# State-space scan layer with causal convolution, plus top-two routed experts

A Trainium2 kernel in raw Bass, and a series of changes to it. Each change is traced through the code, then its result is given.

The kernel runs 8 sequences of 1024 tokens through a projection, a four-tap causal convolution and a chunked state scan, and sends each token through two of eight experts. Each sequence has two 512-column groups of four chunks; `group_act` keeps two groups in `act` by parity, and during the first group's set-up six of the nine routing views `te` lie in the other half of `act`. The tensor engine projects and multiplies into PSUM banks, the scalar engine copies out, applies the first tap and the activations, the vector engine adds the other taps and the per-token products, and gpsimd scatters rows. Counting semaphores such as `proj_ps`, `tap0_done` and `taps_done` order the engines, and many thresholds are computed from the group, tile or chunk number.

## The inputs

The reference program's inputs, by name, type and shape:

~~~text
L0_attn_x: float32 [8, 1024, 128]
L0_attn_ln_w: float32 [128]
L0_attn_ln_b: float32 [128]
L0_attn_W_in: float32 [772, 128]
L0_attn_conv_w: float32 [512, 4]
L0_attn_conv_b: float32 [512]
L0_attn_dt_bias: float32 [4]
L0_attn_A_log: float32 [4]
L0_attn_D: float32 [4]
L0_attn_rms_w: float32 [256]
L0_attn_W_out: float32 [128, 256]
L0_ffn_kernel_router_DE: float32 [128, 8]
L0_ffn_kernel_gating_EDF: float32 [8, 128, 256]
L0_ffn_kernel_up_EDF: float32 [8, 128, 256]
L0_ffn_kernel_down_EFD: float32 [8, 256, 128]
~~~

## The kernel

This version passes the check below. Parts that the changes do not touch are left out, as marked.

~~~python
from contextlib import ExitStack
import concourse.bass as bass
from concourse import mybir
F32 = mybir.dt.float32
F32R = mybir.dt.float32r
BF16 = mybir.dt.bfloat16
I32 = mybir.dt.int32
ALU = mybir.AluOpType
ACT = mybir.ActivationFunctionType
AX = mybir.AxisListType.X
P = 128
NB, SEQ, D = 8, 1024, 128
NT = NB * SEQ // P
NH, HD = 4, 64
DI = NH * HD
NS = 128
CONV = DI + 2 * NS
TAPS = 4
PADW = 4
SW = SEQ + PADW
GT = 512
GC = GT // P
NG = NB * SEQ // GT
SC = SEQ // P
NCT = CONV // P
NAT = NCT + DI // P
XT0, BT, CT, ZT0 = 0, 2, 3, 4
ORDER = (BT, CT, XT0, XT0 + 1, ZT0, ZT0 + 1)
HALO = TAPS - 1
E, F = 8, 256
K = 2
ROUTE = E + NH
PS = 2 * P
MP = K * NT * P // PS + E
ROW = D + 4
R = 4
TURN0, TURN1 = 2, MP // R
EPS = 1e-5
EXP_FLOOR = -104.0
MASKED = -1.0e30
def program(nc, x, ln_w, ln_b, w_in_t, w_dt, conv_w, conv_b, dt_bias, a_log, d_skip, rms_w, w_out_t,
            router, gate_w, up_w, down_w, out):
    ctx = ExitStack()
    with ctx:
        def sb(name, shape, dt=F32):
            return ctx.enter_context(nc.sbuf_tensor(name, shape, dt))
        def sem(name):
            return ctx.enter_context(nc.semaphore(name))
        bank = [ctx.enter_context(nc.psum_tensor(f"bank{i}", [P, 512], F32)) for i in range(8)]
        slots_d = nc.dram_tensor("slots_d", (MP * PS, ROW), F32, kind="Internal").ap()
        moe_d = nc.dram_tensor("moe_d", (K * NT * P, D), F32, kind="Internal").ap()
        cs_d = nc.dram_tensor("cs_d", (2, NT * NH * P), F32, kind="Internal").ap()
        ncs_d = nc.dram_tensor("ncs_d", (2 * NH, NT, P), F32, kind="Internal").ap()
        x_sb = sb("x_sb", [P, NT, D])
        xw_hi = sb("xw_hi", [P, NB * SW], F32R)
        xw_lo = sb("xw_lo", [P, NB * SW], F32R)
        act = sb("act", [P, 2 * NAT * GT])
        raw = sb("raw", [P, NAT * GT])
        w_hi = sb("w_hi", [P, DI + CONV], F32R)
        w_lo = sb("w_lo", [P, DI + CONV], F32R)
# ... lines 61 to 78 left out
        wdt_sb = sb("wdt_sb", [P, NH])
        proj_b = sb("proj_b", [P, NAT])
        stats = sb("stats", [P, NT, 6])
        tok = sb("tok", [P, 11, NT])
# ... lines 83 to 108 left out
        slot_st = sb("slot_st", [P, R, K], I32)
        w_ln = act[:, 0:DI + CONV]
        w_raw, wo_raw = act[:, 2048:2816], act[:, 2816:3072].rearrange("p (j d) -> p j d", j=2)
        proj = raw[:, 0:NCT * (HALO + GT)].rearrange("p (i n) -> p i n", i=NCT)
        route_sb = raw[:, 2064:2064 + NT * ROUTE].rearrange("p (t c) -> p t c", c=ROUTE)
        xn2 = [m_sb[:, u, :] for u in range(2)]
        xt_g = [l_sb[:, u, :] for u in range(2)]
        te = [v.rearrange("p (t e) -> p t e", e=E) for v in
              [act[:, 3072 + i * 512:3072 + (i + 1) * 512] for i in range(6)]
              + [m_sb[:, 0, :], m_sb[:, 1, :], xde[:, :, :].rearrange("p a n -> p (a n)")]]
        th = [act[:, i * 256:(i + 1) * 256].rearrange("p (t h) -> p t h", h=NH) for i in range(6)]
        tv = [small[:, i * NT:(i + 1) * NT] for i in range(10)]
        oh_b = small[:, 640:896].bitcast(BF16).rearrange("p (t e) -> p t e", e=E)
# ... lines 122 to 133 left out
        ht = [raw[:, (2 * R + u * 4) * P:(2 * R + u * 4 + 4) * P] for u in range(2)]
        gu_raw = [raw[:, i * 1024:(i + 1) * 1024] for i in range(3)] + [act[:, 0:1024]]
        gu_hi, gu_lo = xw_hi[:, 0:E * 2 * F], xw_lo[:, 0:E * 2 * F]
        dn_sb = act[:, 1024:1024 + 2 * E * D]
        x_again = [act[:, 3072 + r * D:3072 + (r + 1) * D] for r in range(R)]
        y_ch = [[t[:, o + c * 1024:o + (c + 1) * 1024].rearrange("p (t d) -> p t d", d=D) for c in range(K)]
                for t, o in ((act, 0), (act, 2048), (act, 4096), (raw, 0))]
        ld_w, ld_moe_w, ld_moe_w2, st_zero, st_cs, st_out = (sem(n) for n in (
            "ld_w", "ld_moe_w", "ld_moe_w2", "st_zero", "st_cs", "st_out"))
# ... lines 143 to 174 left out
        def by_head(t):
            return t.rearrange("p (h c) -> p h c", h=NH)
        def tile_ix(nn):
            return bass.ds(nn, 1)
        def per_head(t, nn):
            return t[:, tile_ix(nn), :].rearrange("p a h -> p (a h)").unsqueeze(2).broadcast_to([P, NH, HD])
        block = ctx.enter_context(nc.Block())
        def over_sequences(eng, body):
            body(0)
            with eng.Fori(1, NB - 1) as b:
                body(b)
            body(NB - 1)
        def over_pairs(eng, stages, beside=()):
            def turn(m, checked):
                for r in range(R):
                    for fn, lag in stages:
                        if not checked or 0 <= m * R + r - lag < MP:
                            fn(m + (r - lag) // R, (r - lag) % R)
                    if not checked:
                        for fn in beside:
                            fn(m - TURN0, r)
            lags = [lag for _, lag in stages]
            assert (TURN1 - TURN0) * R == NT and 0 <= min(lags) and max(lags) <= R
            for m in range(TURN0):
                turn(m, True)
            with eng.Fori(TURN0, TURN1) as m:
                turn(m, False)
            for m in range(TURN1, -(-(MP + max(lags)) // R)):
                turn(m, True)
        def is_first(m):
            return isinstance(m, int) and m <= 0
        def is_last(b):
            return isinstance(b, int) and b == NB - 1
        def group_act(g):
            return act[:, (g % 2) * NAT * GT:(g % 2 + 1) * NAT * GT].rearrange("p (t n) -> p t n", n=GT)
        def in_group(j):
            return slice((j % GC) * P, (j % GC + 1) * P)
        @block.sync
        def _(sp):
            for i in range(8):
                sp.dma_start(x_sb[:, 8 * i:8 * i + 8, :], x[:, 8 * i:8 * i + 8, :]).then_inc(ld_x[i], 16)
            for dst, src in ((cols[:, 0:1], ln_w), (cols[:, 1:2], ln_b), (cols[:, 2:6], conv_b), (cols[:, 6:8], d_skip),
                             (cols[:, 8:10], rms_w), (w_raw, w_in_t), (wdt_sb[:, :], w_dt), (rdt_w[:, 0:E], router),
                             (wo_raw, w_out_t), (dtb_in, dt_bias.broadcast_to([P, NH])),
                             (alog_in, a_log.broadcast_to([P, NH])), (taps[:, :, :], conv_w)):
                sp.dma_start(dst, src).then_inc(ld_w, 16)
            sp.wait_ge(consts, 1)
            for i in range(8):
                n = MP * PS // P // 8
                sp.dma_start(slots_d[i * n * P:(i + 1) * n * P, :].rearrange("(t p) c -> p t c", p=P),
                             rows[:, 0, 0, :].unsqueeze(1).broadcast_to([P, n, ROW])).then_inc(st_zero, 16)
            sp.wait_ge(csp_done, 4)
            for hl in range(2):
                sp.dma_start(cs_d[hl].rearrange("(k p l) -> p k l", p=P, l=P),
                             csp[:, hl, :, :].bitcast(F32)).then_inc(st_cs, 16)
                for k in range(2):
                    nt = NT // 2
                    for h in range(NH):
                        sp.dma_start(ncs_d[hl * NH + h, k * nt:(k + 1) * nt, :],
                                     csp[h:P:NH, 2 + hl, k, :].bitcast(F32)).then_inc(st_cs, 16)
# ... lines 235 to 246 left out
            def gate_up_load(dst, e, n, signal):
                for g, w in enumerate((gate_w, up_w)):
                    sp.dma_start(dst.rearrange("p (e g f) -> p e g f", e=n, g=2)[:, :, g, :],
                                 w[e:e + n].rearrange("e d f -> d e f")).then_inc(signal, 16)
            sp.wait_ge(taps_done, NG * NCT * HALO)
            gate_up_load(raw[:, 0:3072], 0, 6, ld_moe_w)
            sp.wait_ge(gate_done, NT - GC)
            gate_up_load(act[:, 0:1024], 6, 2, ld_moe_w2)
            sp.dma_start(dn_sb.rearrange("p (j d) -> p j d", d=D),
                         down_w.rearrange("e (j p) d -> p (e j) d", p=P)).then_inc(ld_moe_w2, 16)
# ... lines 257 to 259 left out
            def slot_load(m, r):
                if not is_first(m):
                    sp.wait_ge(id_done, (m - 1) * R + r + 1)
                sp.dma_start(rows[:, r, :, :], slots_d[bass.ds((m * R + r) * PS, PS), :]
                             .rearrange("(p c) v -> p c v", c=2)).then_inc(ld_slot[r], 16)
            def load_again(m, r):
                sp.wait_ge(place_free, m * R + r + 1)
                sp.dma_start(x_again[r], x[:, tile_ix(m * R + r), :].rearrange("p a d -> p (a d)"))\
                    .then_inc(ld_again[r], 16)
            sp.sem_inc(place_free, R)
            over_pairs(sp, [(slot_load, 0)], [load_again])
            for r in range(R):
                sp.wait_ge(st_moe[r], 16 * 2 * MP // R)
            for k in range(8):
                if k >= 4:
                    sp.wait_ge(total_done, k - 3)
                for c in range(K):
                    sp.dma_start(y_ch[k % 4][c],
                                 moe_d[(c * NT + 8 * k) * P:(c * NT + 8 * k + 8) * P, :]
                                 .rearrange("(t p) d -> p t d", p=P)).then_inc(ld_sum[k], 16)
            for k in range(8):
                sp.wait_ge(total_done, k + 1)
                sp.dma_start(out[:, 8 * k:8 * k + 8, :], x_sb[:, 8 * k:8 * k + 8, :]).then_inc(st_out, 16)
            sp.wait_ge(st_out, 16 * 8)
        @block.gpsimd
        def _(pool):
            n = [0]
            def chain(ins):
                n[0] += 1
                ins.then_inc(pool_chain, 1)
                pool.wait_ge(pool_chain, n[0])
            chain(pool.memset(rows[:, :, :, :], 0.0))
            chain(pool.iota(tokid[:, 0:1], pattern=[[0, 1]], base=K * NT * P, channel_multiplier=1))
            pool.tensor_copy(rows[:, 0, 0, D:D + 1], tokid[:, 0:1]).then_inc(consts, 1)
            for t, v in ((ident, 0.0), (upper, 1.0), (strict_b, 1.0), (mask_b, 0.0)):
                chain(pool.memset(t[:, :], v))
            pool.memset(warm[:, 0:1], 0.0)
            pool.memset(ones[:, :], 1.0)
            chain(pool.memset(ones_b[:, :], 1.0))
            chain(pool.affine_select(out=ident[:, :], in_=ident[:, :], compare_op=ALU.not_equal, fill=1.0, base=0,
                                     pattern=[[-1, P]], channel_multiplier=1))
            chain(pool.affine_select(out=upper[:, :], in_=upper[:, :], compare_op=ALU.is_ge, fill=0.0, base=0,
                                     pattern=[[1, P]], channel_multiplier=-1))
            chain(pool.affine_select(out=strict_b[:, :], in_=strict_b[:, :], compare_op=ALU.is_ge, fill=0.0, base=-1,
                                     pattern=[[1, P]], channel_multiplier=-1))
            chain(pool.affine_select(out=mask_b[:, :], in_=mask_b[:, :], compare_op=ALU.is_ge, fill=MASKED, base=0,
                                     pattern=[[1, P]], channel_multiplier=-1))
# ... lines 307 to 319 left out
            def inputs_to_end(nn, u):
                pool.wait_ge(xdt_done, nn + 1)
                nc.gpsimd.tensor_tensor(by_head(xde[:, u, :]), by_head(xdt[:, u, :]), per_head(e_end, nn),
                                        ALU.mult).then_inc(xde_done, 1)
# ... lines 324 to 337 left out
            def scatter(r, c):
                nc.gpsimd.indirect_dma_start(
                    out=slots_d, out_offset=bass.IndirectOffsetOnAxis(ap=slot_st[:, r, c:c + 1], axis=0),
                    in_=rows[:, r, c, :], in_offset=None).then_inc(scat[r], 16)
            def sequence(b):
                for j in range(SC):
                    nn = b * SC + j
                    if j:
                        pool.wait_ge(state_done, nn)
                        nc.gpsimd.tensor_tensor(by_head(state_k[:, :]), by_head(state[:, :]),
                                                per_head(e_tot, nn), ALU.mult).then_inc(keep_done, 1)
                    prepare_rows(b, j)
                    scatter(j % R, 0)
                    if not (is_last(b) and j == SC - 1):
                        inputs_to_end(nn + 1, (j + 1) % 2)
                    scatter(j % R, 1)
            inputs_to_end(0, 0)
            over_sequences(pool, sequence)
            def moe_scatter(m, r):
                pool.wait_ge(id_done, m * R + r + 1)
                pool.wait_ge(ym_done, m * R + r + 1)
                pool.sem_inc(scatters, 1)
                for c in range(2):
                    nc.gpsimd.indirect_dma_start(
                        out=moe_d, out_offset=bass.IndirectOffsetOnAxis(ap=slot_st[:, r, c:c + 1], axis=0),
                        in_=ym[r][:, c * D:(c + 1) * D], in_offset=None,
                        bounds_check=K * NT * P - 1, oob_is_err=False).then_inc(st_moe[r], 16)
            over_pairs(pool, [(moe_scatter, 0)])
            for k in range(7):
                pool.wait_ge(ld_sum[k], 32)
                nc.gpsimd.tensor_tensor(y_ch[k % 4][0], y_ch[k % 4][0], y_ch[k % 4][1], ALU.add).then_inc(moe_sum, 1)
        @block.scalar
        def _(act_e):
            A = nc.scalar.activation
            n = [0]
            def chain(ins):
                n[0] += 1
                ins.then_inc(act_chain, 1)
                act_e.wait_ge(act_chain, n[0])
            act_e.wait_ge(var_done, 1)
            A(t_b, t_a, ACT.Sqrt).then_inc(sq_r1, 1)
            act_e.wait_ge(q_done, 1)
            A(sq2, q_in, ACT.Sqrt).then_inc(sq_q, 1)
            act_e.wait_ge(ld_w, 16 * 12)
            A(a_pos, alog_in, ACT.Exp).then_inc(a_exp, 1)
            act_e.wait_ge(w_ln_done, 1)
            A(w_hi[:, :], w_ln, ACT.Copy).then_inc(w_hi_done, 1)
            for i in range(2):
                A(wo_sb[:, i, :], wo_raw[:, i, :], ACT.Copy, scale=rms_c[:, i:i + 1]).then_inc(w_hi_done, 1)
            def group(it):
                for u in range(2):
                    g = it * 2 + u
                    act_e.wait_ge(a_tp, g + 1)
                    if not is_first(it):
# ... lines 392 to 407 left out
            def keep_proj(g6, i, par):
                act_e.wait_ge(proj_ps, g6 + i + 1)
                t = ORDER[i]
                A(proj[:, t, HALO:] if t < NCT else group_act(par)[:, t, :], bank[0][:, :], ACT.Identity,
                  bias=proj_b[:, t:t + 1]).then_inc(proj_done, 1)
            def tap0(g6, i, par):
                act_e.wait_ge(proj_done, g6 + i + 1)
                t = ORDER[i]
                A(group_act(par)[:, t, :], proj[:, t, HALO:], ACT.Identity, bias=cb_c[:, t:t + 1],
                  scale=taps[:, t, HALO:]).then_inc(tap0_done, 1)
            def halo(g, par, pair):
                t = slice(BT, CT + 1) if pair == 0 else slice(XT0, XT0 + 2)
                src = proj[:, t, GT:] if par else xw_hi[:, 0:HALO].bitcast(F32).unsqueeze(1).broadcast_to([P, 2, HALO])
                A(proj[:, t, 0:HALO], src, ACT.Copy).then_inc(halo_done, 1)
                act_e.wait_ge(halo_done, g * 2 + pair + 1)
            def silu(g, par):
                A(warm[:, 2:3], warm[:, 0:1], ACT.Silu)
                act_e.wait_ge(taps_done, (g + 1) * NCT * HALO)
                act_e.wait_ge(proj_done, (g + 1) * NAT)
                conv, gate = (act[:, (par * NAT + t) * GT:(par * NAT + t + n) * GT]
                              for t, n in ((0, NCT), (NCT, NAT - NCT)))
                tiles = conv.rearrange("p (t n) -> p t n", t=NCT)
                A(tiles[:, :, 0:P], tiles[:, :, 0:P], ACT.Silu).then_inc(silu_done, 1)
                A(tiles[:, :, P:], tiles[:, :, P:], ACT.Silu).then_inc(silu_done, 1)
                A(gate, gate, ACT.Silu).then_inc(gate_silu, 1)
                A(warm[:, 1:2], warm[:, 0:1], ACT.Exp)
            def decays(nn, u):
                act_e.wait_ge(dd_done, nn + 1)
                A(l_sb[:, u, :], bank[2][:, :], ACT.Exp).then_inc(l_done, 1)
            act_e.wait_ge(e_done, 3)
            halo(0, 0, 0)
            halo(0, 0, 1)
            for i in range(NAT):
                keep_proj(0, i, 0)
                if i < NCT:
                    tap0(0, i, 0)
            act_e.wait_ge(gap_done, 1)
            A(te[3], te[1], ACT.Exp).then_inc(gap_exp, 1)
            act_e.wait_ge(top2_done, 1)
            A(tv[4], tv[3], ACT.Exp).then_inc(top2_exp, 1)
            silu(0, 0)
            decays(0, 0)
            halo(1, 1, 0)
            keep_proj(NAT, 0, 1)
            act_e.wait_ge(dp_done, 1)
            A(tv[7], tv[6], ACT.Exp).then_inc(dp_exp, 1)
            act_e.wait_ge(norm_done, 2)
            act_e.wait_ge(st_zero, 16 * 8)
            act_e.wait_ge(slots_done, 1)
            tap0(NAT, 0, 1)
            def row(nn, r, uses):
                act_e.wait_ge(norm_done, 2)
                if uses is not None:
                    act_e.wait_ge(scat[r], 16 * K * uses)
                t = tile_ix(nn)
                A(rows[:, r, 0, 0:D], x_sb[:, t, :].rearrange("p a d -> p (a d)"), ACT.Identity,
                  bias=nmr1[:, t], scale=r1[:, t]).then_inc(xn_done, 1)
            def keep_out(nn):
                act_e.wait_ge(norm_done, 2)
                act_e.wait_ge(o_done, nn + 1)
                act_e.wait_ge(xn_done, nn + 1)
                A(x_sb[:, tile_ix(nn), :].rearrange("p a d -> p (a d)"), bank[7][:, 0:D], ACT.Copy)
                A(ssq[:, tile_ix(nn)], bank[7][:, D:D + 1], ACT.Copy).then_inc(o_kept, 1)
            def square(nn, u):
                act_e.wait_ge(gate_done, nn + 1)
                A(sq[:, u, :], yg[:, u, :], ACT.Square).then_inc(sq_done, 1)
            def sequence(b):
                first, last = is_first(b), is_last(b)
                for j in range(SC):
                    nn, q, g = b * SC + j, j % GC, j // GC
                    more = not (last and g == 1)
                    nxt, g6 = b * 2 + g + 1, (b * 2 + g + 1) * NAT
                    if q < 3 and not (first and j < 4):
                        keep_out(nn - 4)
                    if q < 3:
                        decays(nn + 1, (j + 1) % 2)
                    row(nn, j % R, None if first and j < R else b * 2 + j // R)
                    if more and q == 0:
                        halo(nxt, 1 - g, 1)
                        keep_proj(g6, 1, 1 - g)
                        if not (first and j < 1):
                            act_e.wait_ge(mid_done, nn)
                        tap0(g6, 1, 1 - g)
                    if more and q == 1:
                        keep_proj(g6, 3, 1 - g)
                    if more and q == 2:
                        keep_proj(g6, 5, 1 - g)
                    if not (first and j < 2):
                        square(nn - 2, j % 2)
                    if more and q == 0:
                        keep_proj(g6, 2, 1 - g)
                    if more and q == 1:
                        tap0(g6, 2, 1 - g)
                        tap0(g6, 3, 1 - g)
                        keep_proj(g6, 4, 1 - g)
                    if q == 2:
                        if not last:
                            act_e.wait_ge(taps_done, nxt * NCT * HALO + 2 * HALO)
                            halo(nxt + 1, g, 0)
                            keep_proj(g6 + NAT, 0, g)
                            act_e.wait_ge(front_done, nn + 2)
                            tap0(g6 + NAT, 0, g)
                        if not (first and j < 4):
                            keep_out(nn - 3)
                        if more:
                            decays(nn + 2, j % 2)
                            silu(nxt, 1 - g)
                    if last and g == 1 and q:
                        weights_high(q - 1)
            def weights_high(i):
# ... lines 518 to 532 left out
            def silu_pair(m, r):
                act_e.wait_ge(gu_done, m * R + r + 1)
                for c in range(2):
                    a = A(l_sb[:, r % 2, c * F:(c + 1) * F], bank[2 + 2 * (r % 2) + c][:, 0:F], ACT.Silu)
                a.then_inc(silu_m, 1)
            def hidden_keep(m, r):
                act_e.wait_ge(ht_done, m * R + r + 1)
                A(ht[r % 2], bank[6][:, :], ACT.Copy).then_inc(hts_done, 1)
            def y_keep(m, r):
                if isinstance(m, int) and m * R + r == MP - 1:
                    act_e.wait_ge(id_done, MP)
                act_e.wait_ge(out_done, m * R + r + 1)
                A(ym[r], bank[1 + 6 * (r % 2)][:, 0:2 * D], ACT.Copy).then_inc(ym_done, 1)
# ... lines 546 to 552 left out
        def _(pe):
# ... lines 554 to 575 left out
            mm(bank[7][:, 0:NH], lnb_b[:, :], wdt_sb[:, :], start=True, stop=True)
            for t in range(NAT):
                c = slice(DI + t * P, DI + (t + 1) * P) if t < NCT else slice((t - NCT) * P, (t - NCT + 1) * P)
                m = mm(bank[7][:, NH + t:NH + t + 1], w_raw[:, c], lnb_c, start=True, stop=True)
# ... lines 580 to 600 left out
            pe.wait_ge(a_lo, NG)
            def project(b, half, g6, i):
                if not (isinstance(g6, int) and g6 + i < 1):
                    pe.wait_ge(proj_done, g6 + i)
                t = ORDER[i]
                c = slice(DI + t * P, DI + (t + 1) * P) if t < NCT else slice((t - NCT) * P, (t - NCT + 1) * P)
                for a, (w, v) in enumerate(((w_hi, xw_hi), (w_hi, xw_lo), (w_lo, xw_hi))):
                    m = mm(bank[0][:, :], w[:, c], v[:, bass.ds(b * SW + PADW + half * GT, GT)], start=(a == 0),
                           stop=(a == 2))
                m.then_inc(proj_ps, 1)
            def exponents(b, j):
                nn, pr, o = b * SC + j, (j // 2) % 2, j % 2
                pe.wait_ge(ld_dd[pr], 32 * (b * 2 + j // 4 + 1))
                if not (is_first(b) and j < 1):
                    pe.wait_ge(l_done, nn)
                mm(bank[2][:, :], dd_l[:, pr, o, :], dd_r[:, pr, o * NH * P:(o + 1) * NH * P], start=True, stop=False)
                mm(bank[2][:, :], ident_b[:, :], mask_b[:, :].unsqueeze(1).broadcast_to([P, NH, P]),
                   start=False, stop=True).then_inc(dd_done, 1)
            def front(b, j):
                if j % GC < 2:
                    pe.wait_ge(silu_done, (b * 2 + j // GC) * 2 + j % GC + 1)
                ab, cs, fb = group_act(j // GC), in_group(j), bank[3 + j % 2]
                mm(fb[:, 0:P], ab[:, BT, cs], ab[:, CT, cs], start=True, stop=True)
                for i, t in enumerate((XT0, XT0 + 1, BT)):
                    tp = nc.tensor.transpose(fb[:, (i + 1) * P:(i + 2) * P], ab[:, t, cs], ident[:, :])
                tp.then_inc(front_done, 1)
            def middle(b, j):
                nn, u = b * SC + j, j % 2
                if is_first(b) and j < 1:
                    pe.wait_ge(m_done, 1)
                else:
                    pe.wait_ge(y_done, nn)
                pe.wait_ge(xde_done, nn + 1)
                for h in range(NH):
                    mm(bank[5][:, h * HD:(h + 1) * HD], m_sb[:, u, h * P:(h + 1) * P],
                       xdt[:, u, h * HD:(h + 1) * HD], start=True, stop=True)
                if j:
                    mm(bank[5][:, DI:2 * DI], group_act(j // GC)[:, CT, in_group(j)], state[:, :], start=True, stop=True)
                mm(bank[6][:, 0:DI], b_sb[:, u, :], xde[:, u, :], start=True, stop=True).then_inc(mid_done, 1)
            def turn_y(nn, u, early):
                pe.wait_ge(y_done, nn + 1)
                if not early:
                    pe.wait_ge(skip_done, nn)
                for c in range(2):
                    tp = nc.tensor.transpose(bank[1][:, c * P:(c + 1) * P], y_sb[:, u, c * P:(c + 1) * P], ident[:, :])
                tp.then_inc(yt_done, 1)
            def project_out(nn, u, early):
                pe.wait_ge(sq_done, nn + 1)
                if not early:
                    pe.wait_ge(o_kept, nn)
                for c in range(2):
                    mm(bank[7][:, 0:D], yg[:, u, c * P:(c + 1) * P], wo_sb[:, c, :], start=(c == 0), stop=(c == 1))
                for c in range(2):
                    m = mm(bank[7][:, D:D + 1], sq[:, u, c * P:(c + 1) * P], ones[:, 0:1], start=(c == 0),
                           stop=(c == 1))
                m.then_inc(o_done, 1)
            pe.wait_ge(e_done, 2)
            pe.wait_ge(csp_done, 4)
            for i in range(NAT):
                project(0, 0, 0, i)
            pe.wait_ge(oh_done, 1)
            ohf = oh_b.rearrange("p t e -> p (t e)")
            mm(bank[4][:, :], strict_b[:, :], ohf, start=True, stop=True)
            mm(bank[5][:, :], ones_b[:, :], ohf, start=True, stop=True).then_inc(rank_ps, 1)
            exponents(0, 0)
            front(0, 0)
            project(0, 1, NAT, 0)
            pe.wait_ge(slots_done, 1)
            def sequence(b):
                first, last = is_first(b), is_last(b)
                for j in range(SC):
                    nn, q, g = b * SC + j, j % GC, j // GC
                    ahead = not (last and j == SC - 1)
                    more = not (last and g == 1) and q < 3
                    nxt = (b if g == 0 else b + 1), 1 - g, (b * 2 + g + 1) * NAT
                    if q < 3:
                        exponents(b, j + 1)
                        front(b, j + 1)
                    if more:
                        project(*nxt, 2 * q + 1)
                    if not (first and j < 3):
                        project_out(nn - 3, (j - 3) % 2, first and j < 4)
                    if ahead and q == 3:
                        front(b, j + 1)
                    middle(b, j)
                    if not (first and j < 1):
                        turn_y(nn - 1, (j - 1) % 2, first and j < 2)
                    if more and q < 2:
                        project(*nxt, 2 * q + 2)
                    if q == 2 and not last:
                        project(b + 1, g, (b * 2 + g + 2) * NAT, 0)
                    if q == 2 and not (last and g == 1):
                        exponents(b, j + 2)
            over_sequences(pe, sequence)
            project_out(NT - 3, (NT - 3) % 2, False)
            turn_y(NT - 1, (NT - 1) % 2, False)
            project_out(NT - 2, (NT - 2) % 2, False)
            project_out(NT - 1, (NT - 1) % 2, False)
            pe.wait_ge(o_kept, NT)
            pe.wait_ge(gu_lo_done, 1)
            pe.wait_ge(eid_done, 1)
            def expert(m, r):
                return pe.value_load(eid[0:1, bass.ds(m * R + r, 1)], min_val=0, max_val=E - 1)
            def gate_up(m, r):
# ... lines 705 to 716 left out
            def turn_h(m, r):
                pe.wait_ge(h_done, m * R + r + 1)
                if not (is_first(m) and r < 1):
                    pe.wait_ge(hts_done, m * R + r)
                for i in range(4):
                    tp = nc.tensor.transpose(bank[6][:, i * P:(i + 1) * P], m_sb[:, r % 2, i * P:(i + 1) * P],
                                             ident[:, :])
                tp.then_inc(ht_done, 1)
            def down(m, r):
                ex = expert(m, r)
                pe.wait_ge(hts_done, m * R + r + 1)
                if not (is_first(m) and r < 2):
                    pe.wait_ge(ym_done, m * R + r - 1)
                for c in range(2):
                    for f in range(2):
                        o = mm(bank[1 + 6 * (r % 2)][:, c * D:(c + 1) * D], ht[r % 2][:, (2 * c + f) * P:(2 * c + f + 1) * P],
                               dn_sb[:, bass.ds(ex * (2 * D) + f * D, D)], start=(f == 0), stop=(f == 1))
                o.then_inc(out_done, 1)
            over_pairs(pe, [(gate_up, 1), (turn_x, 0), (turn_h, 2), (down, 3)])
        @block.vector
        def _(dve):
            V = nc.vector
            n = [0]
            def chain(ins):
                n[0] += 1
                ins.then_inc(dve_chain, 1)
                dve.wait_ge(dve_chain, n[0])
            for t in (xw_hi, xw_lo):
                V.memset(t[:, :].rearrange("p (b s) -> p b s", b=NB)[:, :, 0:PADW].bitcast(F32), 0.0)
            V.memset(dd_l[:, :, :, :].bitcast(F32), 1.0)
            for t in range(NT):
                if t % 8 == 0:
                    dve.wait_ge(ld_x[t // 8], 16)
                st = V.bn_stats(stats[:, t, :], x_sb[:, t, :])
            chain(st)
            me, mo, ve, vo = (stats[:, :, i] for i in (1, 4, 2, 5))
            chain(V.tensor_tensor(mean, me, mo, ALU.add))
            chain(V.tensor_scalar(nm, mean, -0.5, None, ALU.mult))
            chain(V.tensor_tensor(t_a, me, mo, ALU.subtract))
            chain(V.tensor_tensor(t_a, t_a, t_a, ALU.mult))
            chain(V.tensor_tensor(var, ve, vo, ALU.add))
            chain(V.scalar_tensor_tensor(out=var, in0=t_a, scalar=float(D // 4), in1=var, op0=ALU.mult, op1=ALU.add))
# ... lines 759 to 787 left out
            dve.wait_ge(dtb_ps, 1)
            V.tensor_copy(proj_b[:, :], bank[7][:, NH:NH + NAT])
            chain(V.tensor_tensor(dtb, dtb_in, bank[7][:, 0:NH], ALU.add))
            dve.wait_ge(w_hi_done, 3)
            chain(V.tensor_tensor(w_lo[:, :], w_ln, w_hi[:, :].bitcast(F32), ALU.subtract))
            dve.wait_ge(consts, 2)
            for i in range(2):
                for a in range(2):
                    last = V.tensor_copy(dd_r[0:8, i, a * NH * P:(a + 1) * NH * P], ddr0[0:8, :])
            last.then_inc(wdve_done, 1)
            V.tensor_copy(rev, rev_i)
            V.tensor_copy(iota_f, iota_r)
# ... lines 800 to 817 left out
            def over_tok(c):
                return c.unsqueeze(1).broadcast_to([P, NT, NH])
# ... lines 820 to 851 left out
            V.tensor_scalar(nlo, lo.bitcast(F32), -1.0, None, ALU.mult).then_inc(csp_done, 1)
            def other_taps(g, par, lo, hi):
                for n_ in range(lo, hi):
                    i, k = divmod(n_, HALO)
                    t = ORDER[i]
                    if k:
                        dve.wait_ge(taps_done, g * NCT * HALO + n_)
                    else:
                        dve.wait_ge(tap0_done, g * NCT + i + 1)
                    V.scalar_tensor_tensor(out=group_act(par)[:, t, :], in0=proj[:, t, k:k + GT],
                                           scalar=taps[:, t, k:k + 1], in1=group_act(par)[:, t, :],
                                           op0=ALU.mult, op1=ALU.add).then_inc(taps_done, 1)
            def over_e(c):
                return c.unsqueeze(2).broadcast_to([P, NT, E])
            def over_t(c):
                return c.unsqueeze(1).broadcast_to([P, NT, E])
# ... lines 868 to 884 left out
            V.tensor_tensor(oh_b, oh0, oh1, ALU.add).then_inc(oh_done, 1)
            other_taps(0, 0, 0, NCT * HALO)
            dve.wait_ge(gap_exp, 1)
            chain(V.tensor_reduce(tv[0], ex, AX, ALU.add))
# ... lines 889 to 901 left out
            incl = src
            chain(V.tensor_tensor(pos, incl, bank[4][:, :].rearrange("p (t e) -> p t e", e=E), ALU.add))
            chain(V.tensor_tensor(pos, pos, cnt, ALU.subtract))
            chain(V.tensor_scalar(cnt_i, incl[:, NT - 1, :], float(PS - 1), None, ALU.add))
            chain(V.tensor_scalar(cnt_i, cnt_i, PS.bit_length() - 1, None, ALU.arith_shift_right))
            chain(V.tensor_copy(ntl, cnt_i))
            chain(V.memset(base, 0.0))
            for e in range(1, E):
                chain(V.tensor_tensor(base[:, e:e + 1], base[:, e - 1:e], ntl[:, e - 1:e], ALU.add))
            chain(V.tensor_scalar(base_s, base, float(PS), None, ALU.mult))
            chain(V.tensor_tensor(pos, pos, over_t(base_s), ALU.add))
            for c, oh in enumerate((oh0, oh1)):
                chain(V.tensor_tensor(pick, oh, pos, ALU.mult))
                chain(V.tensor_reduce(tv[8], pick, AX, ALU.add))
                chain(V.tensor_copy(slot_i[:, :, c], tv[8]))
            dve.wait_ge(dp_exp, 1)
            chain(V.tensor_scalar(tv[8], tv[7], 1.0, None, ALU.add))
            chain(V.reciprocal(tv[9], tv[8]))
            chain(V.tensor_tensor(meta[:, :, 1, 1], tv[7], tv[9], ALU.mult))
            V.tensor_copy(meta[:, :, 0, 1], tv[9]).then_inc(slots_done, 1)
            dve.wait_ge(e_done, 3)
            def by_token(b, j, fill):
                nn, u = b * SC + j, j % 2
                fb = bank[3 + u]
                dve.wait_ge(front_done, nn + 1)
                V.tensor_tensor(by_head(xdt[:, u, :]), by_head(fb[:, P:P + DI]), per_head(dts, nn),
                                ALU.mult).then_inc(xdt_done, 1)
                V.tensor_copy(b_sb[:, u, :], fb[:, 3 * P:4 * P]).then_inc(b_done, 1)
                fill()
                dve.wait_ge(l_done, nn + 1)
                V.tensor_tensor(m_sb[:, u, :].rearrange("p (h l) -> p h l", h=NH),
                                l_sb[:, u, :].rearrange("p (h l) -> p h l", h=NH),
                                fb[:, 0:P].unsqueeze(1).broadcast_to([P, NH, P]), ALU.mult).then_inc(m_done, 1)
            def outputs(b, j):
                nn, u, later = b * SC + j, j % 2, b * (SC - 1) + j
                dve.wait_ge(mid_done, nn + 1)
                if j:
                    if not (is_first(b) and j == 1):
                        dve.wait_ge(y_done, nn)
                    V.tensor_tensor(by_head(yo_sb[:, :]), by_head(bank[5][:, DI:2 * DI]), per_head(e_cs, nn),
                                    ALU.mult).then_inc(yo_done, 1)
                    dve.wait_ge(keep_done, later)
                    V.tensor_tensor(state[:, :], state_k[:, :], bank[6][:, 0:DI], ALU.add).then_inc(state_done, 1)
                    dve.wait_ge(yo_done, later)
                    V.tensor_tensor(y_sb[:, u, :], yo_sb[:, :], bank[5][:, 0:DI], ALU.add).then_inc(y_done, 1)
                else:
                    V.tensor_copy(state[:, :], bank[6][:, 0:DI]).then_inc(state_done, 1)
                    V.tensor_copy(y_sb[:, u, :], bank[5][:, 0:DI]).then_inc(y_done, 1)
# ... lines 950 to 953 left out
                                                 in1=eid_f[0:1, :], op0=ALU.is_ge, op1=ALU.add))
                V.tensor_copy(eid[:, :], eid_f[0:1, :]).then_inc(eid_done, 1)
            def skip(nn, j):
                ab, cs = group_act(j // GC), in_group(j)
                dve.wait_ge(yt_done, nn + 1)
                if not (isinstance(nn, int) and nn < 1):
                    dve.wait_ge(gate_done, nn)
                for c in range(2):
                    sk = V.scalar_tensor_tensor(out=yd_sb[:, c * P:(c + 1) * P], in0=ab[:, XT0 + c, cs],
                                                scalar=ds_c[:, c:c + 1], in1=bank[1][:, c * P:(c + 1) * P],
                                                op0=ALU.mult, op1=ALU.add)
                sk.then_inc(skip_done, 1)
            def gate(nn, j, group):
                ab, cs, u = group_act(j // GC), in_group(j), j % 2
                dve.wait_ge(skip_done, nn + 1)
                if j % GC == 0:
                    dve.wait_ge(gate_silu, group + 1)
                V.tensor_tensor(yg[:, u, :].rearrange("p (c l) -> p c l", c=2),
                                yd_sb[:, :].rearrange("p (c l) -> p c l", c=2), ab[:, ZT0:ZT0 + 2, cs],
                                ALU.mult).then_inc(gate_done, 1)
            FILL = (((0, 0), (0, 0), (0, 0), (3, 5)),
                    ((5, 6), (0, 0), (0, 0), (6, 8)),
                    ((8, 9), (9, 10), (10, 11), (11, 12)),
                    ((0, 0), (0, 1), (1, 2), (2, 3)))
            by_token(0, 0, lambda: None)
            other_taps(1, 1, 0, HALO)
            def sequence(b):
                first, last = is_first(b), is_last(b)
                for j in range(SC):
                    nn, q, g = b * SC + j, j % GC, j // GC
                    def fill(place):
                        if q == 3 and not last:
                            other_taps(b * 2 + g + 2, g, *FILL[q][place])
                        if q < 3 and not (last and g == 1):
                            other_taps(b * 2 + g + 1, 1 - g, *FILL[q][place])
                    if j:
                        outputs(b, j - 1)
                    elif not first:
                        outputs(b - 1, SC - 1)
                    if not (first and j < 2):
                        skip(nn - 2, (j - 2) % SC)
                    fill(0)
                    if not (first and j < 2):
                        gate(nn - 2, (j - 2) % SC, b * 2 + (j - 2) // GC)
                    fill(1)
                    if not (last and j == SC - 1):
                        by_token(b, j + 1, lambda: fill(2))
                    fill(3)
                    if first and j == 3:
                        pair_experts()
                    if last and g == 1 and q:
                        weights_low(q - 1)
            def weights_low(i):
                dve.wait_ge(gu_hi_done, i + 1)
# ... lines 1008 to 1030 left out
            def destination(m, r):
                if not is_first(m):
                    dve.wait_ge(st_moe[r], 16 * 2 * m)
                V.tensor_copy(slot_st[:, r, :], rows[:, r, :, D]).then_inc(id_done, 1)
# ... lines 1035 to 1058 left out
def kernel(**inputs):
# ... lines 1060 to 1085 left out
    for name, v in arrays.items():
        v = np.ascontiguousarray(v)
        feeds[f"in_{name}"] = v
        args.append(nc.dram_tensor(f"in_{name}", v.shape, mybir.dt.from_np(v.dtype), kind="ExternalInput").ap())
    args.append(nc.dram_tensor("out_0", (P, NT, D), F32, kind="ExternalOutput").ap())
# ... lines 1091 to 1095 left out
~~~

## The check

Each version is built for the chip and then run in the instruction-level simulator with its race detector on. The run must end, and the outputs must be finite and agree with the reference within bounds. A version can fail by a data race (a PSUM bank conflict among them), a semaphore race, a deadlock, NaN or inf, wrong values, a read of memory that it has not written, or a refusal by the build. The simulator fills memory that was never written with NaN and refuses most reads of bytes that still belong to an earlier tile.

## Change 1, to the kernel above

~~~diff
--- before.py
+++ after.py
@@ -35,6 +35,7 @@
 ROW = D + 4
 R = 4
 TURN0, TURN1 = 2, MP // R
+HEAD = {"act": 123, "dve": 167, "pool": 179, "sp": 0}
 EPS = 1e-5
 EXP_FLOOR = -104.0
 MASKED = -1.0e30
@@ -211,6 +212,7 @@
             return slice((j % GC) * P, (j % GC + 1) * P)
         @block.sync
         def _(sp):
+            sp.addr_align(256, offset=HEAD["sp"], max_nops=0)
             for i in range(8):
                 sp.dma_start(x_sb[:, 8 * i:8 * i + 8, :], x[:, 8 * i:8 * i + 8, :]).then_inc(ld_x[i], 16)
             for dst, src in ((cols[:, 0:1], ln_w), (cols[:, 1:2], ln_b), (cols[:, 2:6], conv_b), (cols[:, 6:8], d_skip),
@@ -283,6 +285,7 @@
             sp.wait_ge(st_out, 16 * 8)
         @block.gpsimd
         def _(pool):
+            pool.addr_align(256, offset=HEAD["pool"], max_nops=0)
             n = [0]
             def chain(ins):
                 n[0] += 1
@@ -368,6 +371,7 @@
                 nc.gpsimd.tensor_tensor(y_ch[k % 4][0], y_ch[k % 4][0], y_ch[k % 4][1], ALU.add).then_inc(moe_sum, 1)
         @block.scalar
         def _(act_e):
+            act_e.addr_align(256, offset=HEAD["act"], max_nops=0)
             A = nc.scalar.activation
             n = [0]
             def chain(ins):
@@ -664,7 +668,6 @@
             mm(bank[5][:, :], ones_b[:, :], ohf, start=True, stop=True).then_inc(rank_ps, 1)
             exponents(0, 0)
             front(0, 0)
-            project(0, 1, NAT, 0)
             pe.wait_ge(slots_done, 1)
             def sequence(b):
                 first, last = is_first(b), is_last(b)
@@ -673,15 +676,14 @@
                     ahead = not (last and j == SC - 1)
                     more = not (last and g == 1) and q < 3
                     nxt = (b if g == 0 else b + 1), 1 - g, (b * 2 + g + 1) * NAT
-                    if q < 3:
+                    if ahead:
                         exponents(b, j + 1)
+                    if ahead and q < 3:
                         front(b, j + 1)
                     if more:
-                        project(*nxt, 2 * q + 1)
+                        project(*nxt, 2 * q)
                     if not (first and j < 3):
                         project_out(nn - 3, (j - 3) % 2, first and j < 4)
-                    if ahead and q == 3:
-                        front(b, j + 1)
                     middle(b, j)
                     if not (first and j < 1):
                         turn_y(nn - 1, (j - 1) % 2, first and j < 2)
@@ -735,6 +737,7 @@
             over_pairs(pe, [(gate_up, 1), (turn_x, 0), (turn_h, 2), (down, 3)])
         @block.vector
         def _(dve):
+            dve.addr_align(256, offset=HEAD["dve"], max_nops=0)
             V = nc.vector
             n = [0]
             def chain(ins):
~~~

The change adds `addr_align` to four engines, removes the tensor engine's early `project(0, 1, NAT, 0)` and the `q == 3` call of `front`, widens `exponents`, and renumbers one in-loop `project`. Two things are to be checked: whether `proj_ps` can reach what `keep_proj(NAT, 0, 1)` awaits before `slots_done`, and whether every chunk and `ORDER` index still gets exactly one `front`, `exponents` and `project`.

`keep_proj(NAT, 0, 1)` waits for `proj_ps` at `g6 + i + 1`, which is 7. Each `project` call adds one through `m.then_inc(proj_ps, 1)`. Ahead of `pe.wait_ge(slots_done, 1)` the only `project` calls of the tensor engine are now `project(0, 0, 0, i)` for six values of `i`, so the count stands at 6, and the next call lies in `sequence`, behind that wait. `slots_done` is raised by `V.tensor_copy(meta[:, :, 0, 1], tv[9])`, which stands behind `dve.wait_ge(dp_exp, 1)`. `dp_exp` is raised by `A(tv[7], tv[6], ACT.Exp)`, which the scalar engine issues after `keep_proj(NAT, 0, 1)`. Scalar waits for tensor, tensor for vector and vector for scalar, so none of the three moves.

In the loop, `front(b, j + 1)` is no longer called at `q == 3`, so chunks 4 and 8 have none. `exponents` runs twice for those chunks, once under `if ahead:` and once as `exponents(b, j + 2)`. `project` gets indices 2 and 4 twice, 0 twice from group 2 on, and 1, 3 and 5 never. This second fault is not met, because the loop stands behind the closed circle.

Verdict: it deadlocks.

Result: the version deadlocked.

~~~text
DeadlockException: Deadlock detected!
simulate(): machine quiescent with 11 timeline(s) still parked — deadlock:
  Core 0: ACT waits for PE, PE waits for DVE, DVE waits for ACT.
  The program has branches, so an instruction said to be still to come may never run.
  Core 0: ACT is stuck at I-1284 (Activation, kernel.py:415): proj_ps (Sem183) is 6 and must be >= 7. PE I-2391 (Matmult, kernel.py:612) would add 1, but comes 9 instructions after I-2380, where PE is stuck; 28 more instructions would add to it.
  Core 0: PE is stuck at I-2380 (EventSemaphore, just before kernel.py:620): slots_done (Sem181) is 0 and must be >= 1. DVE I-4577 (TensorCopy, kernel.py:924) would add 1, but comes 3 instructions after I-4571, where DVE is stuck.
[cut]
~~~

## Change 2, to the kernel above

This one passes the check and is taken as given; a later change starts from it.

~~~diff
--- before.py
+++ after.py
@@ -35,6 +35,7 @@
 ROW = D + 4
 R = 4
 TURN0, TURN1 = 2, MP // R
+HEAD = {"act": 123, "dve": 167, "pool": 179, "sp": 0}
 EPS = 1e-5
 EXP_FLOOR = -104.0
 MASKED = -1.0e30
@@ -211,6 +212,7 @@
             return slice((j % GC) * P, (j % GC + 1) * P)
         @block.sync
         def _(sp):
+            sp.addr_align(256, offset=HEAD["sp"], max_nops=0)
             for i in range(8):
                 sp.dma_start(x_sb[:, 8 * i:8 * i + 8, :], x[:, 8 * i:8 * i + 8, :]).then_inc(ld_x[i], 16)
             for dst, src in ((cols[:, 0:1], ln_w), (cols[:, 1:2], ln_b), (cols[:, 2:6], conv_b), (cols[:, 6:8], d_skip),
@@ -283,6 +285,7 @@
             sp.wait_ge(st_out, 16 * 8)
         @block.gpsimd
         def _(pool):
+            pool.addr_align(256, offset=HEAD["pool"], max_nops=0)
             n = [0]
             def chain(ins):
                 n[0] += 1
@@ -368,6 +371,7 @@
                 nc.gpsimd.tensor_tensor(y_ch[k % 4][0], y_ch[k % 4][0], y_ch[k % 4][1], ALU.add).then_inc(moe_sum, 1)
         @block.scalar
         def _(act_e):
+            act_e.addr_align(256, offset=HEAD["act"], max_nops=0)
             A = nc.scalar.activation
             n = [0]
             def chain(ins):
@@ -735,6 +739,7 @@
             over_pairs(pe, [(gate_up, 1), (turn_x, 0), (turn_h, 2), (down, 3)])
         @block.vector
         def _(dve):
+            dve.addr_align(256, offset=HEAD["dve"], max_nops=0)
             V = nc.vector
             n = [0]
             def chain(ins):
~~~

## Change 3, to the kernel above

~~~diff
--- before.py
+++ after.py
@@ -976,7 +976,6 @@
                     ((8, 9), (9, 10), (10, 11), (11, 12)),
                     ((0, 0), (0, 1), (1, 2), (2, 3)))
             by_token(0, 0, lambda: None)
-            other_taps(1, 1, 0, HALO)
             def sequence(b):
                 first, last = is_first(b), is_last(b)
                 for j in range(SC):
~~~

The change removes the vector engine's call `other_taps(1, 1, 0, HALO)` that stood between `by_token(0, 0, ...)` and the sequence loop, and leaves `FILL` as it was. Two things are to be checked: whether taps 0 to 2 of group 1 are still applied to `group_act(1)[:, BT, :]` somewhere, and whether `taps_done` can still reach every value that `other_taps` and `silu` await.

`other_taps(0, 0, 0, NCT * HALO)` covers group 0. Inside the loop, `FILL` holds the pairs `(0, 1), (1, 2), (2, 3)` only in its row for `q == 3`, and that branch works on group `b * 2 + g + 2`, which starts at 2. In the rows for `q < 3` the first pair that applies any tap is `(3, 5)`. No remaining call applies taps 0 to 2 of group 1, so its `BT` tile keeps only what `tap0` wrote.

`taps_done` is raised only inside `other_taps`, on the vector engine, once per tap. Group 0 leaves it at 12. At `b` 0, `j` 0, `fill(3)` calls `other_taps(1, 1, 3, 5)`. Tap 3 has `k` 0, waits for `tap0_done` at 6, runs, and lifts `taps_done` to 13. Tap 4 has `k` 1 and waits for `taps_done` at `1 * 12 + 4`, which is 16. The vector engine is the only one that could add the missing three, and it is the one that waits. `outputs(0, 0)` at `j` 1 is never reached, so `y_done` stays 0, the tensor engine stops in `middle(0, 1)`, and the scalar engine then starves for `proj_ps`. The program deadlocks.

Verdict: it deadlocks.

Result: the version deadlocked.

~~~text
DeadlockException: Deadlock detected!
simulate(): machine quiescent with 26 timeline(s) still parked — deadlock:
  core 0 I-110: parked on SemWait { wait: SyncWait { sync_type: semaphore, id: 190, ant_name: Some("dd_done"), wait_mode: sem_ge_imm, wait_value: Some(4), wait_reg: None }, receive_overhead_ns: 0 }
  core 0 I-1312: parked on SemWait { wait: SyncWait { sync_type: semaphore, id: 183, ant_name: Some("proj_ps"), wait_mode: sem_ge_imm, wait_value: Some(11), wait_reg: None }, receive_overhead_ns: 8 }
  core 0 I-1314: parked on DeviceAcquire { device: Engine { engine: Activation, component: WAIT_STAGE }, role: OTHER, parts: DeviceParts { mask: 65535, mode: 0 } }
  core 0 I-1316: parked on DeviceAcquire { device: Engine { engine: Activation, component: WAIT_STAGE }, role: OTHER, parts: DeviceParts { mask: 65535, mode: 0 } }
[cut]
~~~

## Change 4, to the kernel above

~~~diff
--- before.py
+++ after.py
@@ -919,6 +919,7 @@
             chain(V.reciprocal(tv[9], tv[8]))
             chain(V.tensor_tensor(meta[:, :, 1, 1], tv[7], tv[9], ALU.mult))
             V.tensor_copy(meta[:, :, 0, 1], tv[9]).then_inc(slots_done, 1)
+            other_taps(1, 1, 0, HALO)
             dve.wait_ge(e_done, 3)
             def by_token(b, j, fill):
                 nn, u = b * SC + j, j % 2
~~~

The change adds a call of `other_taps(1, 1, 0, HALO)` on the vector engine between the `slots_done` increment and the `e_done` wait, and the call after `by_token(0, 0, ...)` stays. Two things are to be checked: whether each tap is accumulated exactly once into `group_act(1)[:, BT, :]`, and whether every `taps_done` threshold still stands for the work its waiter needs finished.

Each `other_taps` step reads `group_act(par)[:, t, :]` as `in1` and writes it back with one more tap added. The added call and the one that stays have the same arguments, so taps 0 to 2 go into `group_act(1)[:, BT, :]` twice and the sums are wrong.

The added call takes `taps_done` from 12 to 15, its last tap being the 15th. The second call's first step has `k` 0, so it waits for `tap0_done` at 5, which was met already, and not for `taps_done` at 15. It reads the `act` tile that the last step of the first call wrote. `by_token(0, 0, ...)` between them waits for `front_done` and `l_done`, counts raised by other engines before those taps. No line orders this read after that write, which is a data race, and it is met before any value is compared. The VectorE page of the Trainium skill records that one intervening instruction removed such stale reads, and three stand here, so by that measurement this ordering breach alone need not show on a chip; the doubled taps would. Later thresholds are three taps short as well: `silu(1, 1)` awaits 24.

Verdict: it fails with a data race.

Result: the version failed with a data race.

~~~text
RaceCondition: Single-core race (core 0)
READ(act) without proper synchronization with prior op WRITE(act) which is DVE instruction #292, but this READ is only synchronized with DVE instructions through #291.
Prior Instruction I-4606 : DVE TensorScalarPtr wait:S[taps_done]>=14 out=[dt.float32@act_set+4096:[[6144, 128], [1, 512]]] in=[dt.float32@raw_set+1032:[[3072, 128], [1, 512]], dt.float32@taps_set+10:[[16, 128], [1, 1]], dt.float32@act_set+4096:[[6144, 128], [1, 512]]] op0=AluOpType.mult reverse0=False op1=AluOpType.add reverse1=False apply_transpose=False is_tensor_scalar_addr=False is_scalar_tensor_tensor=True is_tensor_tensor_scan=False negate_second_output=False  update:S[taps_done]++1
[cut]
~~~

## Change 5, on top of change 2

~~~diff
--- before.py
+++ after.py
@@ -739,7 +739,6 @@
             over_pairs(pe, [(gate_up, 1), (turn_x, 0), (turn_h, 2), (down, 3)])
         @block.vector
         def _(dve):
-            dve.addr_align(256, offset=HEAD["dve"], max_nops=0)
             V = nc.vector
             n = [0]
             def chain(ins):
@@ -976,20 +975,17 @@
                 V.tensor_tensor(yg[:, u, :].rearrange("p (c l) -> p c l", c=2),
                                 yd_sb[:, :].rearrange("p (c l) -> p c l", c=2), ab[:, ZT0:ZT0 + 2, cs],
                                 ALU.mult).then_inc(gate_done, 1)
-            FILL = (((0, 0), (0, 0), (0, 0), (3, 5)),
-                    ((5, 6), (0, 0), (0, 0), (6, 8)),
+            FILL = (((0, 0), (0, 0), (0, 1), (1, 4)),
+                    ((4, 5), (5, 6), (0, 0), (6, 8)),
                     ((8, 9), (9, 10), (10, 11), (11, 12)),
-                    ((0, 0), (0, 1), (1, 2), (2, 3)))
+                    ((0, 0),) * 4)
             by_token(0, 0, lambda: None)
-            other_taps(1, 1, 0, HALO)
             def sequence(b):
                 first, last = is_first(b), is_last(b)
                 for j in range(SC):
                     nn, q, g = b * SC + j, j % GC, j // GC
                     def fill(place):
-                        if q == 3 and not last:
-                            other_taps(b * 2 + g + 2, g, *FILL[q][place])
-                        if q < 3 and not (last and g == 1):
+                        if not (last and g == 1):
                             other_taps(b * 2 + g + 1, 1 - g, *FILL[q][place])
                     if j:
                         outputs(b, j - 1)
~~~

The change drops the vector engine's `addr_align` and its early `other_taps(1, 1, 0, HALO)`, and redistributes `FILL` so that a group's twelve taps run at `q` 0 to 2. Two things are to be checked: whether every group from 1 to `NG - 1` gets taps 0 to 11 once and in order, and whether the `tap0_done` and `taps_done` waits between scalar and vector form no cycle.

The new rows of `FILL` give tap 0 and taps 1 to 3 at `q` 0, then 4, 5 and 6 to 7 at `q` 1, then 8, 9, 10 and 11 at `q` 2, and nothing at `q` 3. `fill` passes group `b * 2 + g + 1` except when `last and g == 1`, so groups 1 to 15 each get twelve taps in order. `taps_done` stands at `g * 12 + n_` when step `n_` asks for it, and ends at 12 + 15 * 12 = 192, which is the `NG * NCT * HALO` that sync awaits.

Tap 0 needs the `tap0` issued at `q` 2 one group earlier, or in the prologue for group 1. Tap 3 needs `tap0(g6, 1, 1 - g)` of `q` 0, which stands ahead of `square`. Taps 6 and 9 need those of `q` 1; `square` there waits for `gate(nn - 2)`, which vector issues ahead of both taps. At `q` 2 scalar awaits `nxt * NCT * HALO + 2 * HALO`, reached by tap 5 at `q` 1, so `halo` and `keep_proj` overwrite `proj` only after its readers. `silu` awaits all twelve, and neither taps 8 to 11 nor the vector lines ahead of them need anything that scalar issues after that wait. No cycle forms.

Verdict: it passes the check.

Result: the version passed the check.
